# A change to a kernel

A Trainium2 kernel in raw Bass. Each change is traced through the code before it is run; then its result is given, and at the end why.

## The inputs

The reference program's inputs, by name, type and shape:

~~~text
L0_attn_x: float32 [1, 2048, 128]
L0_attn_phazor_init_re: float32 [128]
L0_attn_phazor_init_im: float32 [128]
L0_attn_phazor_angle: float32 [128]
L0_attn_ln_minus_ln_phazor_abs: float32 [128]
L0_attn_last_conv_re: float32 [128]
L0_attn_last_conv_im: float32 [128]
L0_attn_ln_phazor_scale: float32 [128]
L0_ffn_W_r: float32 [128, 128]
L0_ffn_W_k: float32 [128, 128]
L0_ffn_W_v: float32 [128, 128]
L0_ffn_mu_r: float32 [128]
L0_ffn_mu_k: float32 [128]
L1_attn_norm_g: float32 [128]
L1_attn_norm_b: float32 [128]
L1_attn_f_Win: float32 [512, 128]
L1_attn_f_convw: float32 [256, 1, 4]
L1_attn_f_convb: float32 [256]
L1_attn_f_Wx: float32 [40, 256]
L1_attn_f_Wdt: float32 [256, 8]
L1_attn_f_bdt: float32 [256]
L1_attn_f_Alog: float32 [256, 16]
L1_attn_f_D: float32 [256]
L1_attn_f_Wout: float32 [128, 256]
L1_attn_b_Win: float32 [512, 128]
L1_attn_b_convw: float32 [256, 1, 4]
L1_attn_b_convb: float32 [256]
L1_attn_b_Wx: float32 [40, 256]
L1_attn_b_Wdt: float32 [256, 8]
L1_attn_b_bdt: float32 [256]
L1_attn_b_Alog: float32 [256, 16]
L1_attn_b_D: float32 [256]
L1_attn_b_Wout: float32 [128, 256]
L1_ffn_ln1_g: float32 [128]
L1_ffn_ln1_b: float32 [128]
L1_ffn_ln2_g: float32 [128]
L1_ffn_ln2_b: float32 [128]
L1_ffn_wq: float32 [128, 128]
L1_ffn_bq: float32 [128]
L1_ffn_wk: float32 [128, 128]
L1_ffn_bk: float32 [128]
L1_ffn_wv: float32 [128, 128]
L1_ffn_bv: float32 [128]
L1_ffn_wo: float32 [128, 128]
L1_ffn_bo: float32 [128]
L1_ffn_gate_w: float32 [128, 8]
L1_ffn_gate_b: float32 [8]
L1_ffn_w1: float32 [8, 128, 512]
L1_ffn_b1: float32 [8, 512]
L1_ffn_w2: float32 [8, 512, 128]
L1_ffn_b2: float32 [8, 128]
~~~

## The kernel

This version passes the check below. Parts that the changes do not touch are left out, as marked.

~~~python
from contextlib import ExitStack
import numpy as np
import concourse.bass as bass
from concourse import mybir
F32 = mybir.dt.float32
BF16 = mybir.dt.bfloat16
I32 = mybir.dt.int32
U32 = mybir.dt.uint32
ALU = mybir.AluOpType
ACT = mybir.ActivationFunctionType
AX = mybir.AxisListType
P = 128
T = 2048
NT = T // P
CH = 512
NCH = T // CH
TPC = CH // P
EPS = 1e-5
TWO_PI = 2 * np.pi
SIN_SCALE = 6.283185
ROUND = 12582912.0
NH, HD = 16, 8
NE, NF = 8, 512
NFB = NF // P
NSLOT = NT + NE - 1
DI, NS, KC, DR = 256, 16, 4, 8
NB = DI // P
VECS = ["init_re", "init_im", "angle", "lnml", "lc_re", "lc_im", "ln_scale", "mu_r", "mu_k",
# ... lines 29 to 32 left out
VCOL = {n: i for i, n in enumerate(VECS)}
NV = len(VECS)
class Shared:
    def enter_sem(self, nc, name):
        handle = nc.alloc_semaphore(name=name)
        self.sems.append(handle)
        return handle
    def end_stage(self, nc):
        nc.clear_and_free_semaphores(self.sems)
        nc.all_engine_barrier()
        self.sems = []
def natural(dram):
    return dram.rearrange("o (i p) d -> p (o i) d", p=P)
def layer0_stage(nc, S, dr):
    with ExitStack() as ctx:
        def sb(name, shape, dt=F32):
            return ctx.enter_context(nc.sbuf_tensor(name, shape, dt))
        def sem(name):
            return S.enter_sem(nc, name)
        X = sb("l0_x", [P, NT, P])
        XN = S.v_all[:, :].rearrange("p (i d) -> p i d", i=NT)
# ... lines 54 to 74 left out
        W = sb("l0_w", [P, 3, P])
# ... lines 76 to 95 left out
        def V(name):
            return S.vec[:, VCOL[name]:VCOL[name] + 1]
# ... lines 98 to 133 left out
        def _(act):
            act.wait_ge(vec_in, 16)
            act.activation(decay, V("lnml"), ACT.Exp).then_inc(decay_ready, 1)
            act.wait_ge(decs_ready, 1)
            act.activation(r_abs, dec_s, ACT.Exp, scale=-1.0).then_inc(rabs_ready, 1)
            act.wait_ge(var_ready, 1)
            act.activation(lnv[:, :], w2v[:, :], ACT.Ln).then_inc(act_c, 1)
            act.wait_ge(act_c, 1)
            act.activation(rstd[:, :], lnv[:, :], ACT.Exp, scale=-0.5).then_inc(rstd_ready, 1)
            for c in range(NCH):
                act.wait_ge(xT_psum, c + 1)
                act.activation(xpad[:, 1 + c * CH:1 + (c + 1) * CH], banks[c][:, :], ACT.Copy).then_inc(xT_ready, 1)
            act.wait_ge(turn_ready, 1)
            act.activation(sinT[:, :], turns[:, :], ACT.Sin, scale=SIN_SCALE).then_inc(trig_ready, 1)
            act.wait_ge(turn_ready, 2)
            act.activation(cosT[:, :], whole[:, :], ACT.Sin, scale=SIN_SCALE).then_inc(trig_ready, 1)
            for c in range(NCH):
                act.wait_ge(proj_done, 2 * c + 1)
# ... lines 152 to 156 left out
            act.wait_ge(act_c, 2)
            act.activation(rstd[:, :], lnv[:, :], ACT.Exp, scale=-0.5).then_inc(rstd1_ready, 1)
            act.wait_ge(w2_ready, 1)
            act.activation(lnv[:, :], w2v[:, :], ACT.Ln).then_inc(act_c, 1)
            act.wait_ge(act_c, 3)
            act.activation(rstd2[:, :], lnv[:, :], ACT.Exp, scale=-0.5).then_inc(rstd2_ready, 1)
            for c in range(NCH):
                act.wait_ge(xh_psum, 2 * c + 1)
# ... lines 165 to 168 left out
        def _(dve):
            count = [0]
            def link(ins):
                count[0] += 1
                ins.then_inc(dve_c, 1)
                dve.wait_ge(dve_c, count[0])
# ... lines 175 to 243 left out
            for c in range(NCH):
                dve.wait_ge(back_done, c + 1)
                link(dve.tensor_tensor(X[:, TPC * c:TPC * (c + 1), :], X[:, TPC * c:TPC * (c + 1), :],
                                       banks[c][:, :].rearrange("p (i d) -> p i d", d=P), ALU.add))
                for i in range(TPC * c, TPC * (c + 1)):
                    last = dve.bn_stats(st6[:, i, :], X[:, i, :])
            link(last)
            for i in range(NT):
                last = dve.bn_aggr(mv[:, i, :], st6[:, i, :])
            link(last)
            dve.tensor_scalar(w2v[:, :], mv[:, :, 1], EPS, None, ALU.add).then_inc(var1_ready, 1)
            dve.wait_ge(rstd1_ready, 1)
            for i in range(NT):
                last = dve.tensor_scalar(S.xn1[:, i, :], X[:, i, :], mv[:, i, 0:1], rstd[:, i:i + 1],
                                         ALU.subtract, ALU.mult)
            link(dve.tensor_tensor(w2v[:, :], rstd[:, :], rstd[:, :], ALU.mult))
            link(dve.tensor_tensor(w2v[:, :], w2v[:, :], mv[:, :, 1], ALU.mult))
            link(dve.tensor_scalar(w2v[:, :], w2v[:, :], EPS, None, ALU.add))
            dve.sem_inc(w2_ready, 1)
            link(dve.tensor_tensor(S.res[:, :, :], X[:, :, :], S.xn1[:, :, :], ALU.add))
            dve.wait_ge(rstd2_ready, 1)
            for i in range(NT):
                dve.tensor_scalar(XN[:, i, :], S.xn1[:, i, :], rstd2[:, i:i + 1], None, ALU.mult).then_inc(xh_ready, 1)
        @block.tensor
        def _(pe):
            pe.wait_ge(ident_ready, 2)
            for i in range(NT):
                pe.wait_ge(xn_ready, i + 1)
                mm = pe.transpose(banks[i // TPC][:, P * (i % TPC):P * (i % TPC + 1)], XN[:, i, :], ident_w[:, :])
                if i % TPC == TPC - 1:
                    mm.then_inc(xT_psum, 1)
            pe.wait_ge(w_in, 16)
            pe.wait_ge(mixin_ready, 2)
            pe.wait_ge(xT_ready, NCH)
            def value(c):
                pe.wait_ge(sq_done, c + 1)
                if c >= 2:
                    pe.wait_ge(val_free, c - 1)
                pe.matmul(banks[4 + c % 2][:, :], W[:, 2, :], kact[:, c * CH:(c + 1) * CH],
                          start=True, stop=True).then_inc(val_done, 1)
            for c in range(NCH):
                if c >= 2:
                    pe.wait_ge(act_done, 2 * (c - 1))
                pe.matmul(banks[2 * (c % 2)][:, :], W[:, 0, :], xr[:, c * CH:(c + 1) * CH],
                          start=True, stop=True).then_inc(proj_done, 1)
                pe.matmul(banks[2 * (c % 2) + 1][:, :], W[:, 1, :], xk[:, c * CH:(c + 1) * CH],
                          start=True, stop=True).then_inc(proj_done, 1)
                if c >= 1:
                    value(c - 1)
            value(NCH - 1)
            pe.wait_ge(act_done, 2 * NCH)
            for c in range(NCH):
                pe.wait_ge(mix_ready, c + 1)
                for i in range(TPC * c, TPC * (c + 1)):
                    mm = pe.transpose(banks[c][:, P * (i % TPC):P * (i % TPC + 1)],
                                      s_mix[:, P * i:P * (i + 1)], ident_w[:, :])
                mm.then_inc(back_done, 1)
            pe.wait_ge(w2_ready, 1)
            for c in range(NCH):
                pe.wait_ge(xh_ready, TPC * (c + 1))
                for i in range(TPC):
                    mm = pe.transpose(banks[c][:, P * i:P * (i + 1)], XN[:, TPC * c + i, :], ident_w[:, :])
                mm.then_inc(xh_psum, 1)
                for i in range(TPC):
                    k = TPC - 1 - i
                    mm = pe.matmul(banks[4 + c][:, P * k:P * (k + 1)], XN[:, TPC * c + i, :], S.flip[:, :],
                                   start=True, stop=True)
                mm.then_inc(xh_psum, 1)
NG = 4
HG = NH // NG
DQ = 7 * HD
DM = DQ + 3
VW = 32
BC = 2 * NS
GC = 32
SP4 = P // GC
NQ = NS // SP4
NJ = P // GC
NTILE = (DI // GC) * NQ
NN = 2 * NCH
def front_stage(nc, S, dr):
    with ExitStack() as ctx:
        def sb(name, shape, dt=F32):
            return ctx.enter_context(nc.sbuf_tensor(name, shape, dt))
        def sem(name):
            return S.enter_sem(nc, name)
        NSTEP = NG * NCH
        NU = NSTEP * NT
        JOBS = 2 * TPC * NCH
        LEAD = 10
        NUS = 6
        ROWS = HG * TPC
        qs, ks = sb("at_qs", [P, 2, HG // 2 * T], BF16), sb("at_ks", [P, 2, HG // 2 * T], BF16)
        vg_all = sb("at_vg", [P, 2 * NT * HG * VW])
        vg = vg_all[:, :].rearrange("p (b i j c) -> p b i j c", b=2, i=NT, j=HG)
        hn, rem = vg_all[:, 0:T], vg_all[:, T:2 * T]
        probs_all = sb("at_probs", [P, 2 * 2 * 2 * CH])
        probs = probs_all[:, :].rearrange("p (b h t) -> p b h t", b=2, h=2)
        ones = sb("at_ones", [3, T], BF16)
        osb = sb("at_osb", [P, CH])
        mpart = sb("at_mpart", [P, 2, HG, TPC, NCH])
        mneg = sb("at_mneg", [P, HG, TPC])
        mrem = sb("at_mrem", [P, HG, TPC])
        m3 = sb("at_m3", [P, HG, 3, TPC], BF16)
        mrow = sb("at_mrow", [3 * ROWS, P], BF16)
        rden = sb("at_rden", [P, TPC, HG])
        xm, low = sb("mp_xm", [P, 2, KC - 1 + CH]), sb("mp_low", [P, 2, KC - 1 + CH])
        u, z = sb("mp_u", [P, NUS, NB, CH]), sb("mp_z", [P, 2, NB, CH])
        soft_dt = sb("mp_soft_dt", [P, 2 * 4 * NB * CH])
        soft, dt = (soft_dt[:, 4 * NB * CH * i:4 * NB * CH * (i + 1)].rearrange("p (m b t) -> p m b t", m=4, b=NB)
                    for i in range(2))
        parts = [t[:, :].bitcast(BF16)[:, 0:3 * T].rearrange("p (i t) -> p i t", i=3) for t in (probs_all, soft_dt)]
        bcx = sb("mp_bcx", [BC + DR, 2, CH])
        s_banks = [[S.banks[0], S.banks[1]], [S.banks[2], S.banks[3]]]
        s_pair = S.sc01, S.sc23
        o_bank, ring = S.banks[4], S.banks[5:8]
        prep = S.banks[0:4]
        hn_ready, qk_psum, f_ready, hi_ready = sem("ap_hn"), sem("ap_qk_psum"), sem("ap_f"), sem("ap_hi")
        rem_ready, parts_ready, v_psum, v_ready = sem("ap_rem"), sem("ap_parts"), sem("ap_v_psum"), sem("ap_v")
        ones_ready, ones_in, identb_ready = sem("ap_ones"), sem("ap_ones_in"), sem("ap_identb")
        stored = [sem("ap_stored_q"), sem("ap_stored_k")]
        loaded = [[sem(f"at_loaded{g}{jp}") for jp in range(HG // 2)] for g in range(NG)]
        mrow_in = sem("at_mrow_in")
        ring_full, ring_free = sem("at_ring_full"), sem("at_ring_free")
        neg_ready, split, m3_ready = sem("at_neg"), sem("at_split"), sem("at_m3")
        scores, probs_ready, weighed = sem("at_scores"), sem("at_probs_ready"), sem("at_weighed")
        vg_clear, vg_ready = sem("at_vg_clear"), sem("at_vg_ready")
        o_copied, rden_ready = sem("at_o_copied"), sem("at_rden_ready")
        taps_ready, xm_ready = sem("mp_taps"), sem("mp_xm")
        conv_begun, tap_done, conv_done, u_ready = sem("mp_conv_begun"), sem("mp_tap"), sem("mp_conv"), sem("mp_u_ready")
        prep_full, prep_free = sem("mp_full"), sem("mp_free")
        exp_ready, ln_ready, dt_ready, dtu_ready = sem("mp_exp"), sem("mp_ln"), sem("mp_dt"), sem("mp_dtu")
        z_st, bc_st = ([sem(f"mp_{n}_st{p}") for p in range(2)] for n in ("z", "bc"))
        dt_st = [sem(f"mp_dt_st{p}") for p in range(4)]
        u_st, dtu_st = [sem(f"mp_u_st{n}") for n in range(NN)], [sem(f"mp_dtu_st{n}") for n in range(NN)]
        late_in, consts, aexp_ready = sem("late_in"), sem("late_consts"), sem("late_aexp")
        block = ctx.enter_context(nc.Block())
        LOADS = 3 * 2 * 2
        MT_AT, OT_AT = 13, 3
        def V(name):
            return S.vec[:, VCOL[name]:VCOL[name] + 1]
        def cols(c):
            return slice(c * CH, (c + 1) * CH)
        def half(b, n):
            return slice(64 * b, 64 * b + n)
        def of_pair(jp, t0, n):
            return slice(jp * T + t0, jp * T + t0 + n)
        class Ring:
            def __init__(self):
                self.used = 0
            def take(self):
                self.used += 1
                return self.used - 1
        def pair_job(n):
            s, m = divmod(n, JOBS)
            jp, rest = divmod(m, TPC * NCH)
            i, kc = divmod(rest, NCH)
            return s, jp, i, kc
        def jobs_beside(u, half):
            n = JOBS + LEAD + 2 * u + half
            return [n] if n < NSTEP * JOBS else []
        rows_at, turned_at, uses = {0: 2 * JOBS + 1}, {}, 2 * (JOBS + LEAD) + 1
        for i in range(NU):
            s, kt = divmod(i, NT)
            uses += 2 * len(jobs_beside(i, 0))
            if s and kt == OT_AT:
                uses += 1
                turned_at[s - 1] = uses
            if s + 1 < NSTEP and kt == MT_AT:
                uses += 1
                rows_at[s + 1] = uses
            uses += 2 * len(jobs_beside(i, 1))
        def uz_of(p):
            return [(k, n, b) for n in (2 * p, 2 * p + 1) for k in "UZ" for b in range(NB)]
        def xd_of(p):
            return [("X", n) for n in (2 * p, 2 * p + 1)] + [("D", n, b) for n in (2 * p, 2 * p + 1) for b in range(NB)]
        NP = NN // 2
        STEPS = uz_of(0)
        for p in range(NP):
            STEPS += (uz_of(p + 1) if p + 1 < NP else []) + xd_of(p)
        USE = {key: i for i, key in enumerate(STEPS)}
        ALONE = 2 * len(uz_of(0))
        @block.sync
        def _(sp):
            def load(g, j):
                h, buf = HG * g + j, g % 2
                at = of_pair(j // 2, 0, T)
                for i, n in enumerate((3, 3, 1)):
                    rows = slice(64 * (j % 2) + 3 * HD * i, 64 * (j % 2) + 3 * HD * i + n * HD)
                    sp.dma_start(qs[rows, buf, at], S.qk_dram[0][i:i + 1, HD * h:HD * (h + 1), :].to_broadcast([n, HD, T]))\
                        .then_inc(loaded[g][j // 2], 16)
                    sp.dma_start(ks[rows, buf, at], S.qk_dram[1][0:n, HD * h:HD * (h + 1), :])\
                        .then_inc(loaded[g][j // 2], 16)
            def place_max(s):
                sp.wait_ge(ring_free, rows_at[s])
                g, c = divmod(s, NCH)
                for j in range(HG):
                    lo = 64 * (j % 2)
                    sp.dma_start(qs[lo + DQ:lo + DM, g % 2, of_pair(j // 2, c * CH, CH)]
                                 .rearrange("r (i p) -> r i p", p=P),
                                 mrow[3 * TPC * j:3 * TPC * (j + 1), :]).then_inc(mrow_in, 16)
            def rows_of(dram, n):
                return dram[n // NCH].rearrange("(b p) t -> p b t", p=P)[:, :, cols(n % NCH)]
            def store_uz(n):
                sp.wait_ge(prep_free, USE["U", n, NB - 1] + 1)
                sp.wait_ge(u_ready, n + 1)
                sp.dma_start(rows_of(S.u_d, n), u[:, n % NUS, :, :]).then_inc(u_st[n], 16)
                sp.wait_ge(prep_free, USE["Z", n, NB - 1] + 1)
                sp.dma_start(rows_of(S.z_d, n), z[:, n % 2, :, :]).then_inc(z_st[n % 2], 16)
            def store_bc(n):
                sp.wait_ge(prep_free, USE["X", n] + 1)
                sp.dma_start(S.bc_d[n // NCH][:, cols(n % NCH)], bcx[0:BC, n % 2, :]).then_inc(bc_st[n % 2], 16)
            def store_dt(n):
                sp.wait_ge(dt_ready, n + 1)
                sp.dma_start(rows_of(S.dt_d, n), dt[:, n % 4, :, :]).then_inc(dt_st[n % 4], 16)
            def store_dtu(n):
                sp.wait_ge(dtu_ready, n + 1)
                sp.dma_start(rows_of(S.dtu_d, n), u[:, n % NUS, :, :]).then_inc(dtu_st[n], 16)
            def both(store, p):
                store(2 * p)
                store(2 * p + 1)
            sp.wait_ge(ones_ready, 1)
            for buf in range(2):
                for lo in (0, 64):
                    sp.dma_start(ks[lo + DQ:lo + DM, buf, :].rearrange("r (h t) -> r h t", t=T),
                                 ones[0:3, :].unsqueeze(1).to_broadcast([3, HG // 2, T])).then_inc(ones_in, 16)
            for w in range(2):
                for c in range(NCH):
                    sp.wait_ge(parts_ready, NCH * w + c + 1)
                    sp.dma_start(S.qk_dram[w].rearrange("i f t -> f i t")[:, :, cols(c)], parts[w][:, :, cols(c)])\
                        .then_inc(stored[w], 16)
            both(store_uz, 0)
            for w in range(2):
                sp.wait_ge(stored[w], 16 * NCH)
            for j in range(HG):
                load(0, j)
            both(store_uz, 1)
            for p in range(2):
                both(store_bc, p)
                both(store_dt, p)
                both(store_dtu, p)
                both(store_uz, p + 2)
            place_max(0)
            for p in range(2, NP):
                both(store_bc, p)
                both(store_dt, p)
                both(store_dtu, p)
            for j in range(HG):
                load(1, j)
            for t, n in ((S.wo[:, :], "wo"), (S.gw[:, :], "gate_w"), (S.gb[:, :], "gate_b")):
                sp.dma_start(t, dr[n]).then_inc(late_in, 16)
            for d in range(2):
                sp.dma_start(S.aneg[:, d, :], dr["alog"][d]).then_inc(late_in, 16)
                sp.dma_start(S.w_out[:, d, :, :], dr["w_out"][d].rearrange("(b p) e -> p b e", p=P)).then_inc(late_in, 16)
            for s in range(1, NSTEP):
                place_max(s)
                g, c = divmod(s, NCH)
                if 1 <= g < NG - 1 and c < 2:
                    sp.wait_ge(scores, 2 * NT * NCH * g)
                    load(g + 1, 2 * c)
                    load(g + 1, 2 * c + 1)
            sp.wait_ge(mrow_in, 16 * HG * NSTEP)
            sp.wait_ge(ones_in, 16 * 4)
            sp.wait_ge(late_in, 16 * 7)
            for st in (u_st, z_st, bc_st, dt_st, dtu_st):
                for s in st:
                    sp.wait_ge(s, 16 * NN // len(st))
        @block.gpsimd
        def _(pool):
            def scaled_taps(d):
                pool.tensor_tensor(S.taps[:, d, :, :], S.taps[:, d, :, :],
                                   S.w_in[:, d, P:DI].unsqueeze(1).to_broadcast([P, KC, P]), ALU.mult).then_inc(taps_ready, 1)
            def scaled_input(n):
                pool.wait_ge(dt_ready, n + 1)
                pool.wait_ge(u_st[n], 16)
                pool.tensor_tensor(u[:, n % NUS, :, :], dt[:, n % 4, :, :], u[:, n % NUS, :, :], ALU.mult).then_inc(dtu_ready, 1)
            def values(g):
                if g == 0:
                    pool.wait_ge(v_ready, NCH)
                if g >= 2:
                    pool.wait_ge(weighed, NCH * NT * (g - 1))
                pool.tensor_copy(vg[:, g % 2, :, :, 0:HD],
                                 S.v[:, g, :, :].rearrange("p i (j d) -> p i j d", d=HD)).then_inc(vg_ready, 1)
            def split_max(s):
                pool.wait_ge(neg_ready, s + 1)
                if s:
                    pool.wait_ge(ring_free, rows_at[s - 1])
                pool.tensor_copy(m3[:, :, 0, :], mneg[:, :, :]).then_inc(split, 1)
                pool.wait_ge(split, 3 * s + 1)
                pool.tensor_tensor(mrem[:, :, :], mneg[:, :, :], m3[:, :, 0, :], ALU.subtract).then_inc(split, 1)
                pool.wait_ge(split, 3 * s + 2)
                pool.tensor_copy(m3[:, :, 1, :], mrem[:, :, :]).then_inc(split, 1)
                pool.wait_ge(split, 3 * s + 3)
                pool.tensor_tensor(m3[:, :, 2, :], mrem[:, :, :], m3[:, :, 1, :], ALU.subtract).then_inc(m3_ready, 1)
            pool.memset(ones[:, :], 1.0).then_inc(ones_ready, 1)
            scaled_taps(0)
# ... lines 540 to 551 left out
            for n in range(4, NN):
                scaled_input(n)
            pool.tensor_tensor(S.xn1[:, :, :], S.xn1[:, :, :], S.bo[:, :].unsqueeze(1).to_broadcast([P, NT, P]), ALU.add)\
                .then_inc(consts, 1)
            for d in range(2):
# ... lines 557 to 571 left out
        def _(act):
            def queries_keys(w, c):
                act.wait_ge(qk_psum, NCH * w + c + 1)
                if w:
                    act.wait_ge(parts_ready, c + 1)
                act.activation(rem[:, cols(c)], S.banks[4 * w + c], ACT.Identity, bias=V(("bq", "bk")[w])).then_inc(f_ready, 1)
                act.wait_ge(f_ready, NCH * w + c + 1)
                act.activation(parts[w][:, 0, cols(c)], rem[:, cols(c)], ACT.Copy).then_inc(hi_ready, 1)
# ... lines 580 to 610 left out
            def convolved(n):
                act.wait_ge(conv_done, n + 1)
                act.activation(u[:, n % NUS, 0, :], u[:, n % NUS, 0, :], ACT.Silu, bias=V(f"{'fb'[n // NCH]}_convb0")).then_inc(u_ready, 1)
            def softened(p):
                for n in (2 * p, 2 * p + 1):
                    act.wait_ge(prep_free, USE["D", n, NB - 1] + 1)
                    act.activation(soft[:, n % 4, :, :], soft[:, n % 4, :, :], ACT.Exp, scale=-1.0).then_inc(exp_ready, 1)
                for n in (2 * p, 2 * p + 1):
                    act.wait_ge(exp_ready, n + 1)
                    act.activation(soft[:, n % 4, :, :], soft[:, n % 4, :, :], ACT.Ln, bias=1.0).then_inc(ln_ready, 1)
            for w in range(2):
                for c in range(NCH):
                    queries_keys(w, c)
            for key in uz_of(0):
                empty(key)
            for p in range(NP):
                convolved(2 * p)
                convolved(2 * p + 1)
                for key in uz_of(p + 1) if p + 1 < NP else []:
                    empty(key)
                for key in xd_of(p):
                    empty(key)
                softened(p)
            for u_ in range(NU):
                s, kt = divmod(u_, NT)
                if u_ >= 2:
                    act.wait_ge(weighed, u_ - 1)
                for p in range(2):
                    act.wait_ge(scores, 2 * u_ + p + 1)
                    act.activation(probs[:, u_ % 2, p, :], s_pair[p], ACT.Exp, scale=float(HD) ** -0.5).then_inc(probs_ready, 1)
                if s and kt == 0:
                    act.wait_ge(weighed, u_)
                    if s >= 2:
                        act.wait_ge(ring_full, turned_at[s - 2])
                    act.activation(osb[:, :], o_bank, ACT.Copy).then_inc(o_copied, 1)
                if u_ == 2 * NT:
                    act.wait_ge(late_in, 16 * 7)
                    act.activation(S.aneg[:, :, :], S.aneg[:, :, :], ACT.Exp).then_inc(aexp_ready, 1)
            act.wait_ge(weighed, NU)
            act.wait_ge(ring_full, turned_at[NSTEP - 2])
            act.activation(osb[:, :], o_bank, ACT.Copy).then_inc(o_copied, 1)
        @block.vector
        def _(dve):
            r = Ring()
            def maxima(n):
                s, jp, i, kc = pair_job(n)
                for b in range(2):
                    x = r.take()
                    dve.wait_ge(ring_full, x + 1)
                    if s >= 2 and i == 0 and kc == 0:
                        dve.wait_ge(neg_ready, s - 1)
                    dve.reduce_max(mpart[:, s % 2, 2 * jp + b, i, kc:kc + 1], ring[x % 3], AX.X).then_inc(ring_free, 1)
                if n % JOBS == JOBS - 1:
                    dve.wait_ge(ring_free, r.used)
                    if s:
                        dve.wait_ge(m3_ready, s)
                    dve.tensor_reduce(mneg[:, :, :].rearrange("p j i -> p (j i)"),
                                      mpart[:, s % 2, :, :, :].rearrange("p j i c -> p (j i) c"),
                                      AX.X, ALU.max, negate=True).then_inc(neg_ready, 1)
            def place_rows(s):
                x = r.take()
                dve.wait_ge(ring_full, x + 1)
                if s:
                    dve.wait_ge(mrow_in, 16 * HG * s)
                dve.tensor_copy(mrow[:, :], ring[x % 3].bitcast(BF16)[0:3 * ROWS, 0:P]).then_inc(ring_free, 1)
            def norm_out(s):
                x = r.take()
                g, c = divmod(s, NCH)
                dve.wait_ge(ring_full, x + 1)
                turned = ring[x % 3].rearrange("p (i j c) -> p i j c", i=TPC, c=VW)
                if s:
                    dve.wait_ge(ring_free, turned_at[s - 1])
                dve.reciprocal(rden[:, :, :], turned[:, :, :, HD]).then_inc(rden_ready, 1)
                dve.wait_ge(rden_ready, s + 1)
                dve.tensor_tensor(S.v[:, g, TPC * c:TPC * (c + 1), :].rearrange("p i (j d) -> p i j d", d=HD),
                                  turned[:, :, :, 0:HD], rden[:, :, :].unsqueeze(3).to_broadcast([P, TPC, HG, HD]),
                                  ALU.mult).then_inc(ring_free, 1)
            def parts_of(w, c):
                n = NCH * w + c + 1
                dve.wait_ge(hi_ready, n)
                dve.tensor_tensor(rem[:, cols(c)], rem[:, cols(c)], parts[w][:, 0, cols(c)], ALU.subtract).then_inc(rem_ready, 1)
                dve.wait_ge(rem_ready, 2 * n - 1)
                dve.tensor_copy(parts[w][:, 1, cols(c)], rem[:, cols(c)]).then_inc(rem_ready, 1)
                dve.wait_ge(rem_ready, 2 * n)
                dve.tensor_tensor(parts[w][:, 2, cols(c)], rem[:, cols(c)], parts[w][:, 1, cols(c)], ALU.subtract).then_inc(parts_ready, 1)
            def normed_input(n):
                d, c = divmod(n, NCH)
                if n >= 2:
                    dve.wait_ge(prep_full, USE["Z", n - 2, NB - 1] + 1)
                if c == 0:
                    dve.memset(xm[:, n % 2, 0:KC - 1], 0.0)
                    out, src = xm[:, n % 2, KC - 1:], S.xh[:, d, cols(c)]
                else:
                    out, src = xm[:, n % 2, :], S.xh[:, d, c * CH - KC + 1:(c + 1) * CH]
                dve.tensor_scalar(out, src, V("norm_g"), V("norm_b"), ALU.mult, ALU.add).then_inc(xm_ready, 1)
            def convolve(n):
                d, c = divmod(n, NCH)
                x, to = low[:, n % 2, :], u[:, n % NUS, 0, :]
                if n >= NUS:
                    dve.wait_ge(dtu_st[n - NUS], 16)
                if n >= 2:
                    dve.wait_ge(conv_done, n - 1)
                if c == 0:
                    dve.memset(x[:, 0:KC - 1], 0.0).then_inc(conv_begun, 1)
                else:
                    dve.wait_ge(prep_free, USE["U", n - 1, 0] + 1)
                    dve.tensor_copy(x[:, 0:KC - 1], low[:, 1 - n % 2, CH:]).then_inc(conv_begun, 1)
                dve.wait_ge(prep_free, USE["U", n, 0] + 1)
                dve.wait_ge(conv_begun, n + 1)
                dve.tensor_scalar(to, x[:, 0:CH], V(f"{'fb'[d]}_tap0"), None, ALU.mult).then_inc(tap_done, 1)
                for i in range(1, KC):
                    dve.wait_ge(tap_done, (KC - 1) * n + i)
                    dve.scalar_tensor_tensor(to, x[:, i:i + CH], V(f"{'fb'[d]}_tap{i}"), to, ALU.mult, ALU.add)\
                        .then_inc(tap_done if i < KC - 1 else conv_done, 1)
            def softplus(n):
                dve.wait_ge(prep_free, USE["D", n, NB - 1] + 1)
                dve.wait_ge(ln_ready, n + 1)
                dve.tensor_tensor(dt[:, n % 4, :, :], dt[:, n % 4, :, :], soft[:, n % 4, :, :], ALU.add).then_inc(dt_ready, 1)
            for c in range(NCH):
                dve.tensor_scalar(hn[:, cols(c)], S.xh[:, 0, cols(c)], V("ln1_g"), V("ln1_b"), ALU.mult, ALU.add).then_inc(hn_ready, 1)
            normed_input(0)
            normed_input(1)
            for w in range(2):
                for c in range(NCH):
                    parts_of(w, c)
            for c in range(NCH):
                dve.wait_ge(v_psum, c + 1)
                dve.tensor_tensor(S.v[:, :, TPC * c:TPC * (c + 1), :],
                                  S.banks[4 + c].rearrange("p (i g d) -> p g i d", i=TPC, g=NG),
                                  S.bv[:, :].rearrange("p (g d) -> p g d", g=NG).unsqueeze(2).to_broadcast([P, NG, TPC, HG * HD]),
                                  ALU.add).then_inc(v_ready, 1)
            convolve(0)
            normed_input(2)
            normed_input(3)
            convolve(1)
            dve.tensor_copy(S.identb[:, :], S.ident[:, :]).then_inc(identb_ready, 1)
            convolve(2)
            normed_input(4)
            normed_input(5)
            convolve(3)
            for n in range(JOBS + LEAD):
                maxima(n)
                if n == 10:
                    softplus(0)
                    softplus(1)
                if n == 14:
                    normed_input(6)
                    normed_input(7)
                if n == 23:
                    softplus(2)
                    softplus(3)
                if n == JOBS - 1:
                    place_rows(0)
                if n in (12, 16, 26, 30):
                    convolve({12: 4, 16: 5, 26: 6, 30: 7}[n])
                if n == 36:
                    softplus(4)
                    softplus(5)
            for u_ in range(NU):
                s, kt = divmod(u_, NT)
                for n in jobs_beside(u_, 0):
                    maxima(n)
                if s and kt == OT_AT:
                    norm_out(s - 1)
                if s + 1 < NSTEP and kt == MT_AT:
                    place_rows(s + 1)
                for n in jobs_beside(u_, 1):
                    maxima(n)
                if u_ == 1:
                    softplus(6)
                    softplus(7)
            norm_out(NSTEP - 1)
        @block.tensor
        def _(pe):
            r = Ring()
            def step(key):
                k, n = key[:2]
                d, x = n // NCH, USE[key]
                out = prep[x % 4]
                if x < 4:
                    pe.wait_ge(f_ready, x + 1)
                else:
                    pe.wait_ge(prep_free, x - 3)
                if k == "U" and key[2] == 0:
                    pe.wait_ge(xm_ready, n + 1)
                    mm = pe.matmul(out, S.w_in[:, d, 0:P], xm[:, n % 2, KC - 1:], start=True, stop=True)
                elif k == "U":
                    pe.wait_ge(taps_ready, d + 1)
                    pe.wait_ge(xm_ready, n + 1)
                    for i in range(KC):
                        mm = pe.matmul(out, S.taps[:, d, i, :], xm[:, n % 2, i:i + CH],
                                       start=(i == 0), stop=(i == KC - 1))
                elif k == "Z":
                    b = key[2]
                    mm = pe.matmul(out, S.w_in[:, d, DI + P * b:DI + P * (b + 1)], xm[:, n % 2, KC - 1:], start=True, stop=True)
                elif k == "X":
                    pe.wait_ge(prep_free, USE["U", n, NB - 1] + 1)
                    pe.wait_ge(u_ready, n + 1)
                    for b in range(NB):
                        mm = pe.matmul(out[0:BC + DR, :], S.w_x[:, d, b, :], u[:, n % NUS, b, :], start=(b == 0), stop=(b == NB - 1))
                else:
                    b = key[2]
                    pe.wait_ge(prep_free, USE["X", n] + 1)
                    mm = pe.matmul(out, S.w_dt[BC:BC + DR, d, P * b:P * (b + 1)], bcx[BC:BC + DR, n % 2, :], start=True, stop=True)
                mm.then_inc(prep_full, 1)
            def maxima(n):
                s, jp, i, kc = pair_job(n)
                g, c = divmod(s, NCH)
                buf = g % 2
                x, y = r.take(), r.take()
                if c == 0 and i == 0 and kc == 0:
                    pe.wait_ge(loaded[g][jp], 16 * LOADS)
                if y < 3:
                    pe.wait_ge(v_ready, NCH)
                else:
                    pe.wait_ge(ring_free, y - 2)
                for b, z_ in enumerate((x, y)):
                    pe.matmul(ring[z_ % 3], qs[half(b, DQ), buf, of_pair(jp, c * CH + i * P, P)],
                              ks[half(b, DQ), buf, of_pair(jp, kc * CH, CH)], start=True, stop=True).then_inc(ring_full, 1)
            def turn_max(s):
                x = r.take()
                pe.wait_ge(m3_ready, s + 1)
                pe.wait_ge(identb_ready, 1)
                pe.wait_ge(ring_free, x - 2)
                pe.transpose(ring[x % 3].bitcast(BF16)[0:3 * ROWS, 0:P], m3[:, :, :, :].rearrange("p j r i -> p (j r i)"),
                             S.identb[:, :]).then_inc(ring_full, 1)
            def turn_out(s):
                x = r.take()
                pe.wait_ge(o_copied, s + 1)
                pe.wait_ge(ring_free, x - 2)
                for i in range(TPC):
                    mm = pe.transpose(ring[x % 3][:, P * i:P * (i + 1)], osb[:, P * i:P * (i + 1)], S.ident[:, :])
                mm.then_inc(ring_full, 1)
            def score(u_, p):
                s, kt = divmod(u_, NT)
                g, c = divmod(s, NCH)
                if u_:
                    pe.wait_ge(probs_ready, 2 * u_ + p - 1)
                else:
                    pe.wait_ge(prep_free, len(STEPS))
                    pe.wait_ge(ones_in, 16 * 4)
                for b in range(2):
                    mm = pe.matmul(s_banks[p][b], ks[half(b, DM), g % 2, of_pair(p, kt * P, P)],
                                   qs[half(b, DM), g % 2, of_pair(p, c * CH, CH)], start=True, stop=True)
                mm.then_inc(scores, 1)
            def weigh(u_):
                s, kt = divmod(u_, NT)
                g = s // NCH
                if kt == 0:
                    if s:
                        pe.wait_ge(o_copied, s)
                    pe.wait_ge(vg_ready, g + 1)
                pe.wait_ge(probs_ready, 2 * u_ + 2)
                for j in range(HG):
                    mm = pe.matmul(o_bank[VW * j:VW * (j + 1), :], vg[:, g % 2, kt, j, :],
                                   probs[:, u_ % 2, j // 2, CH * (j % 2):CH * (j % 2 + 1)],
                                   start=(kt == 0), stop=(kt == NT - 1), tile_position=(0, VW * j))
                mm.then_inc(weighed, 1)
            for w in range(2):
                for c in range(NCH):
                    if w == 0:
                        pe.wait_ge(hn_ready, c + 1)
                    pe.matmul(S.banks[4 * w + c], S.w_qkv[:, w, :], hn[:, cols(c)], start=True, stop=True).then_inc(qk_psum, 1)
            for key in STEPS[:4]:
                step(key)
            for c in range(NCH):
                pe.wait_ge(f_ready, NCH + c + 1)
                for i in range(TPC):
                    t = TPC * c + i
                    mm = pe.matmul(S.banks[4 + c][:, P * i:P * (i + 1)], hn[:, P * t:P * (t + 1)], S.w_qkv[:, 2, :],
                                   start=True, stop=True)
# ... lines 882 to 909 left out
def tail_stage(nc, S, dr):
    with ExitStack() as ctx:
        def sb(n, shape, dt=F32):
            return ctx.enter_context(nc.sbuf_tensor(f"t_{n}", shape, dt))
        def sem(n):
            return S.enter_sem(nc, f"t_{n}")
        PB = NQ * NJ
        PC = NB * PB
        NK = NN * PC
        NR = NK // NJ
        ND, NI, NHP, NBC = 4, 4, 3, 5
        W, NX = 4, 4
        XT = -(-NSLOT // NX)
        FIRST_SLOT = 17
        GATHER = 46
        SCATTER = 10
        def at(k):
            i, rest = divmod(k, PB)
            return (i,) + divmod(rest, NJ)
        def on_pool(k):
            r, j = divmod(k, NJ)
            return not SCATTER <= r < SCATTER + 4 and not GATHER <= r < GATHER + 4 and (j == 0 or j == 2 and r % 4 == 1)
# ... lines 932 to 937 left out
        def chunk_at(r, shift):
            n, rest = divmod(r - shift, 8)
            return n if r >= 0 and rest == 0 and 0 <= n < NN else None
        def slot_at(r, shift):
            s = r - FIRST_SLOT - shift
            return s if 0 <= s < NSLOT else None
# ... lines 944 to 964 left out
        USE = {key: x for x, key in enumerate(ordered)}
# ... lines 966 to 986 left out
        before, every, first = sb("before", [P, P]), sb("every", [P, P]), sb("first", [P, NE, NT])
# ... lines 988 to 994 left out
        oin, oT = x[:, 0:NT, :], y[:, 0:NT, :].rearrange("p i d -> p (i d)")
        xn = moved = S.xn1
        x_dram, y_dram = (nc.dram_tensor(f"t_{n}", [NSLOT * P, P], F32).ap() for n in ("rows", "done"))
        decay, y_bank, ring = S.banks[0:ND], S.banks[ND], S.banks[ND + 1:8]
        R = len(ring)
# ... lines 1000 to 1015 left out
        def V(n):
            return S.vec[:, VCOL[n]:VCOL[n] + 1]
        def cols(c):
            return slice(c * CH, (c + 1) * CH)
        def bank(*key):
            return ring[USE[key] % R]
# ... lines 1022 to 1056 left out
            def load_rows(n):
                if n == 0:
                    sp.wait_ge(scattered, 16 * NT)
                part = slice(XT * n, min(XT * (n + 1), NSLOT))
                sp.dma_start(x[:, part, :], x_dram.rearrange("(s p) d -> p s d", p=P)[:, part, :]).then_inc(x_in[n], 16)
# ... lines 1062 to 1073 left out
            def store_result(s):
                sp.wait_ge(emptied["act"], EMPTIED[USE["Y", s]][1])
                sp.dma_start(y_dram[P * s:P * (s + 1), :], y[:, s, :]).then_inc(y_st, 16)
# ... lines 1077 to 1111 left out
            def scatter(i):
                if i == 0:
                    pool.wait_ge(zeroed, 16)
                    pool.wait_ge(pos_ready, 1)
                pool.indirect_dma_start(x_dram, bass.IndirectOffsetOnAxis(ap=pos[:, i:i + 1], axis=0),
                                        xn[:, i, :], None).then_inc(scattered, 16)
            def gather(i):
                if i == 0:
                    pool.wait_ge(y_st, 16 * NSLOT)
                    pool.wait_ge(scattered, 16 * NT)
                pool.indirect_dma_start(moved[:, i, :], None, y_dram,
                                        bass.IndirectOffsetOnAxis(ap=pos[:, i:i + 1], axis=0)).then_inc(gathered[i // TPC], 16)
            def weigh(k):
                if k < 0 or not on_pool(k):
                    return
                i, q, j = at(k)
                r = k // NJ
                pool.wait_ge(scanned, k + 1)
                if r >= 2:
                    pool.wait_ge(summed, r - 1)
                pool.tensor_tensor(hc[:, r % 2, j, :], hp[:, by_pool[k] % NHP, :], cs[:, (NQ * (i // NB) + q) % NBC, :],
                                   ALU.mult).then_inc(pool_weighed, 1)
# ... lines 1134 to 1152 left out
        def _(act):
            def full(*key):
                act.wait_ge(side_full, USE[key] + 1)
            def normed(c):
                full("N", c)
                act.activation(hn2[:, c, :], bank("N", c), ACT.Identity, bias=V("ln2_b"), scale=V("ln2_g"))\
                    .then_inc(emptied["act"], 1)
            def turned(s):
                full("T", s)
                if s >= 2:
                    act.wait_ge(side_full, USE["H", s - 2] + 1)
                act.activation(xT[:, s % 2, :], bank("T", s)[:, 0:P], ACT.Identity, bias=V("ln2_b"), scale=V("ln2_g"))\
                    .then_inc(emptied["act"], 1)
            def hidden(s):
                full("H", s)
                if s >= 2:
                    act.wait_ge(side_full, USE["Y", s - 2] + 1)
                for f in range(NFB):
                    ins = act.activation(mid[:, s % 2, f, :], bank("H", s)[:, P * f:P * (f + 1)], ACT.Relu,
                                         bias=b1[:, s % W, f:f + 1])
                ins.then_inc(emptied["act"], 1)
            def result(s):
                full("Y", s)
                act.activation(y[:, s, :], bank("Y", s)[:, 0:P], ACT.Copy).then_inc(emptied["act"], 1)
            def backward_out(n):
                full("O", n)
                if n > NCH:
                    act.wait_ge(side_full, USE["F", n - 1] + 1)
                act.activation(nat[:, :], bank("O", n), ACT.Copy).then_inc(emptied["act"], 1)
            def spread_decay(k):
# ... lines 1183 to 1193 left out
                m = NQ * (NJ * b + j) + q
                act.activation(decay[k % ND], dts[:, i % 2, j, :], ACT.Exp, scale=S.aneg[:, n // NCH, m:m + 1])\
                    .then_inc(decay_ready, 1)
            def keep(k):
                if k < 0 or k // PC % NCH == NCH - 1:
                    return
                if on_pool(k):
                    act.wait_ge(scanned, k + 1)
                    h = hp[:, by_pool[k] % NHP, :]
                else:
                    act.wait_ge(dve_weighed, by_dve[k] + 1)
                    h = decay[k % ND]
                act.activation(last[:, k % PC:k % PC + 1], h[:, CH - 1:CH], ACT.Copy).then_inc(kept, 1)
# ... lines 1207 to 1209 left out
            for k in range(NK):
# ... lines 1211 to 1227 left out
                if k == 2:
                    act.wait_ge(var_ready, 1)
                    act.activation(lnv[:, :], lnv[:, :], ACT.Ln).then_inc(act_c, 1)
                    act.wait_ge(act_c, 1)
                    act.activation(rstd[:, :], lnv[:, :], ACT.Exp, scale=-0.5).then_inc(rstd_ready, 1)
            backward_out(NN - 1)
        @block.vector
        def _(dve):
            links = [0]
            def link(ins):
                links[0] += 1
                ins.then_inc(dve_c, 1)
                dve.wait_ge(dve_c, links[0])
            res_free = []
            def add_to(r, what):
                return dve.tensor_tensor(r, r, what, ALU.add)
            def added_before():
                for sem_, n in res_free[-1:]:
                    dve.wait_ge(sem_, n)
            def logits(c):
                dve.wait_ge(side_full, USE["L", c] + 1)
                dve.tensor_tensor(lg[:, TPC * c:TPC * (c + 1), :],
                                  bank("L", c)[:, 0:TPC * NE].rearrange("p (i e) -> p i e", e=NE),
                                  S.gb[:, :].unsqueeze(1).to_broadcast([P, TPC, NE]), ALU.add).then_inc(emptied["dve"], 1)
            def choose():
                dve.wait_ge(emptied["dve"], EMPTIED[USE["L", NCH - 1]][1])
                link(dve.tensor_reduce(top[:, :], lg[:, :, :], AX.X, ALU.max))
                link(dve.tensor_tensor(pick[:, :, :], lg[:, :, :], top[:, :].unsqueeze(2).to_broadcast([P, NT, NE]),
                                       ALU.is_ge))
                link(dve.tensor_tensor(pick[:, :, :], pick[:, :, :], prio[:, :].unsqueeze(1).to_broadcast([P, NT, NE]),
                                       ALU.mult))
                link(dve.tensor_reduce(top[:, :], pick[:, :, :], AX.X, ALU.max))
                dve.tensor_tensor(oh[:, :, :], pick[:, :, :].rearrange("p i e -> p e i"),
                                  top[:, :].unsqueeze(1).to_broadcast([P, NE, NT]), ALU.is_equal).then_inc(oh_ready, 1)
# ... lines 1262 to 1273 left out
            def place_tokens():
                link(dve.tensor_tensor(starts[:, :], ends[:, :], tiles[:, :], ALU.subtract))
                link(dve.tensor_scalar(starts[:, :], starts[:, :], float(P), None, ALU.mult))
                dve.wait_ge(emptied["dve"], EMPTIED[USE["C",]][1])
                link(dve.tensor_tensor(rank[:, :, :], rank[:, :, :], starts[:, :].unsqueeze(2).to_broadcast([P, NE, NT]), ALU.add))
                link(dve.tensor_tensor(rank[:, :, :], rank[:, :, :], oh[:, :, :], ALU.mult))
                link(dve.tensor_reduce(posf[:, :], rank[:, :, :].rearrange("p e i -> p i e"), AX.X, ALU.add))
                dve.tensor_copy(pos[:, :], posf[:, :]).then_inc(pos_ready, 1)
            def experts_of_tiles():
                link(dve.tensor_tensor(passed[:, :, :], ends[:, :].unsqueeze(1).to_broadcast([P, NSLOT, NE]),
                                       slots[:, :].unsqueeze(2).to_broadcast([P, NSLOT, NE]), ALU.is_le))
                link(dve.tensor_reduce(eidf[:, :], passed[:, :, :], AX.X, ALU.add))
                link(dve.tensor_scalar(eidf[:, :], eidf[:, :], float(NE - 1), None, ALU.min))
                dve.tensor_copy(eid[:, :], eidf[:, :]).then_inc(eid_ready, 1)
# ... lines 1288 to 1299 left out
            def gate(i):
                n, b = divmod(i, NB)
                dve.wait_ge(summed, NQ * (i + 1))
                dve.wait_ge(uz_in[i % 2], 16 * 2 * (i // 2 + 1))
                if b == 0 and n >= 2:
                    dve.wait_ge(side_full, USE["O", n - 2] + 1)
                dve.tensor_tensor(gated[:, n % 2, b, :], uz[:, i % 2, 1, :], y_bank, ALU.mult).then_inc(y_free, 1)
            def forward_out(n):
                dve.wait_ge(side_full, USE["O", n] + 1)
                added_before()
                add_to(S.res[:, TPC * n:TPC * (n + 1), :], bank("O", n).rearrange("p (i d) -> p i d", d=P))\
                    .then_inc(emptied["dve"], 1)
                res_free.append((emptied["dve"], EMPTIED[USE["O", n]][1]))
            def backward_out(n):
                dve.wait_ge(side_full, USE["F", n] + 1)
                added_before()
                for i in range(TPC):
                    t = NT - 1 - (TPC * (n - NCH) + i)
                    ins = add_to(S.res[:, t, :], bank("F", n)[:, P * i:P * (i + 1)])
                ins.then_inc(emptied["dve"], 1)
                res_free.append((emptied["dve"], EMPTIED[USE["F", n]][1]))
            def standardize(c):
                dve.wait_ge(rstd_ready, 1)
                dve.wait_ge(res_c, c + 1)
                for i in range(TPC * c, TPC * (c + 1)):
                    dve.tensor_scalar(xn[:, i, :], S.xn1[:, i, :], mv[:, i, 0:1], rstd[:, i:i + 1],
                                      ALU.subtract, ALU.mult).then_inc(xn_ready, 1)
            def attended_out(c):
                add_to(S.res[:, TPC * c:TPC * (c + 1), :], S.xn1[:, TPC * c:TPC * (c + 1), :]).then_inc(res_c, 1)
                res_free.append((res_c, c + 1))
            def experts_out(c):
                dve.wait_ge(gathered[c], 16 * TPC)
                added_before()
                add_to(S.res[:, TPC * c:TPC * (c + 1), :], moved[:, TPC * c:TPC * (c + 1), :]).then_inc(res_c, 1)
                res_free.append((res_c, NCH + c + 1))
            for c in range(NCH):
# ... lines 1336 to 1341 left out
            for c in range(NCH):
                x2 = S.xn1[:, TPC * c:TPC * (c + 1), :]
                dve.wait_ge(o_done, c + 1)
                add_to(x2, S.banks[4 + c].rearrange("p (i d) -> p i d", d=P)).then_inc(o_added, 1)
                dve.wait_ge(o_added, c + 1)
                for i in range(TPC * c, TPC * (c + 1)):
                    ins = dve.bn_stats(st6[:, i, :], S.xn1[:, i, :])
            link(ins)
            for i in range(NT):
# ... lines 1351 to 1395 left out
            def take(*key):
                x = USE[key]
                if x < R:
                    pe.wait_ge(o_added, NCH)
                else:
                    who, n = EMPTIED[x - R]
                    pe.wait_ge(emptied[who], n)
                return ring[x % R]
            def turn_normed(c):
                out = take("N", c)
                pe.wait_ge(xn_ready, TPC * (c + 1))
                for i in range(TPC):
                    mm = pe.transpose(out[:, P * i:P * (i + 1)], xn[:, TPC * c + i, :], S.ident[:, :])
                mm.then_inc(side_full, 1)
            def logits(c):
                out = take("L", c)
                pe.wait_ge(emptied["act"], EMPTIED[USE["N", c]][1])
                for i in range(TPC):
                    mm = pe.matmul(out[:, NE * i:NE * (i + 1)], hn2[:, c, P * i:P * (i + 1)], S.gw[:, :], start=True, stop=True)
                mm.then_inc(side_full, 1)
            def count_chosen():
                out = take("C")
                chosen = oh[:, :, :].rearrange("p e i -> p (e i)")
                pe.wait_ge(pool_c, 7)
                pe.wait_ge(oh_ready, 1)
                pe.matmul(out[:, 0:NE * NT], before[:, :], chosen, start=True, stop=True)
                pe.matmul(out[:, NE * NT:2 * NE * NT], every[:, :], chosen, start=True, stop=True).then_inc(side_full, 1)
            def turn_rows(s):
                out = take("T", s)
                pe.wait_ge(x_in[s // XT], 16)
                pe.transpose(out[:, 0:P], x[:, s, :], S.ident[:, :]).then_inc(side_full, 1)
            def hidden(s):
                out = take("H", s)
                pe.wait_ge(emptied["act"], EMPTIED[USE["T", s]][1])
                pe.wait_ge(w_ld[s % W], 16 * 4 * (s // W + 1))
                for f in range(NFB):
                    mm = pe.matmul(out[:, P * f:P * (f + 1)], w1[:, s % W, P * f:P * (f + 1)], xT[:, s % 2, :],
                                   start=True, stop=True)
                mm.then_inc(side_full, 1)
            def result(s):
                out = take("Y", s)
                pe.wait_ge(emptied["act"], EMPTIED[USE["H", s]][1])
                pe.matmul(out[:, 0:P], every[0:1, :], b2[:, s % W, :], start=True, stop=False)
                for f in range(NFB):
                    mm = pe.matmul(out[:, 0:P], mid[:, s % 2, f, :], w2[:, s % W, f, :], start=False, stop=(f == NFB - 1))
                mm.then_inc(side_full, 1)
            def project_out(n):
                out = take("O", n)
                pe.wait_ge(y_free, NB * (n + 1))
                for i in range(TPC):
                    for b in range(NB):
                        mm = pe.matmul(out[:, P * i:P * (i + 1)], gated[:, n % 2, b, P * i:P * (i + 1)], S.w_out[:, n // NCH, b, :],
                                       start=(b == 0), stop=(b == NB - 1))
                mm.then_inc(side_full, 1)
            def flip(n):
                out = take("F", n)
                pe.wait_ge(emptied["act"], EMPTIED[USE["O", n]][1])
                pe.matmul(out, S.flip[:, :], nat[:, :], start=True, stop=True).then_inc(side_full, 1)
# ... lines 1454 to 1504 left out
def build(nc, dr, out):
    with ExitStack() as ctx:
        S = Shared()
        S.sems = []
        S.ident = ctx.enter_context(nc.sbuf_tensor("ident", [P, P], F32))
        S.flip = ctx.enter_context(nc.sbuf_tensor("flip", [P, P], F32))
        S.vec = ctx.enter_context(nc.sbuf_tensor("vec", [P, NV], F32))
        S.res = ctx.enter_context(nc.sbuf_tensor("res", [P, NT, P], F32))
        S.xn1 = ctx.enter_context(nc.sbuf_tensor("xn1", [P, NT, P], F32))
        psum = ctx.enter_context(nc.psum_tensor("psum", [P, 8 * CH], F32))
        S.psum = psum
        S.banks = [psum[:, i * CH:(i + 1) * CH] for i in range(8)]
        S.sc01, S.sc23 = psum[:, 0:2 * CH], psum[:, 2 * CH:4 * CH]
        def sb(level, n, shape, dt=F32):
            return level.enter_context(nc.sbuf_tensor(n, shape, dt))
        S.v_all = sb(ctx, "at_v", [P, T])
        S.v = S.v_all[:, :].rearrange("p (g i d) -> p g i d", g=NG, i=NT)
        S.identb = sb(ctx, "identb", [P, P], BF16)
        S.wo, S.bo, S.gw, S.gb = sb(ctx, "wo", [P, P]), sb(ctx, "bo", [P, P]), sb(ctx, "gw", [P, NE]), sb(ctx, "gb", [P, NE])
        S.aneg, S.w_out = sb(ctx, "aneg", [P, 2, NTILE]), sb(ctx, "w_out", [P, 2, NB, P])
        S.diag, S.stack = sb(ctx, "diag", [P, 2, NB, P]), sb(ctx, "stack", [P, GC])
        S.qk_dram = [nc.dram_tensor(f"{n}_parts", [3, P, T], BF16).ap() for n in "qk"]
        S.dt_d, S.dtu_d, S.u_d, S.z_d = (nc.dram_tensor(f"mp_{n}_d", [2, DI, T], F32).ap() for n in ("dt", "dtu", "u", "z"))
        S.bc_d = nc.dram_tensor("mp_bc_d", [2, BC, T], F32).ap()
# ... lines 1529 to 1539 left out
        with nc.semaphore("out_done") as out_done, nc.Block() as block:
            @block.sync
            def _(sp):
                sp.dma_start(natural(out), S.res[:, :, :]).then_inc(out_done, 16)
                sp.wait_ge(out_done, 16)
def pack(inputs):
# ... lines 1546 to 1582 left out
def kernel(**inputs):
    import concourse.bacc as bacc
    from concourse.bass_utils import run_bass_kernel_spmd
    nc = bacc.Bacc("TRN2", target_bir_lowering=False, num_devices=1)
    arrays = pack(inputs)
    dr = {k: nc.dram_tensor(f"in_{k}", v.shape, mybir.dt.from_np(v.dtype), kind="ExternalInput").ap()
          for k, v in arrays.items()}
    out = nc.dram_tensor("out_0", (1, T, P), F32, kind="ExternalOutput").ap()
    build(nc, dr, out)
    r = run_bass_kernel_spmd(nc, [{f"in_{k}": v for k, v in arrays.items()}], core_ids=[0])
    return r.results[0]["out_0"]
~~~

## The check

Each version is built for the chip and then run in the instruction-level simulator with its race detector on. The run must end, and the outputs must be finite and agree with the reference within bounds. A version can fail by a data race, a semaphore race, a deadlock, NaN or inf, wrong values, a read of memory that it has not written, or a refusal by the build. The simulator fills memory that was never written with NaN and refuses most reads of bytes that still belong to an earlier tile.

## Change 1, to the kernel above

~~~diff
--- before.py
+++ after.py
@@ -743,6 +743,7 @@
             normed_input(2)
             normed_input(3)
             convolve(1)
+            dve.tensor_tensor_reduce(out=mrem[:,:,:], in0=mpart[:,0,:,:,0], in1=mpart[:,0,:,:,1], scale=1.0, scalar=-1e30, op0=ALU.add, op1=ALU.max, accum_out=rden[:,0,0:1])
             dve.tensor_copy(S.identb[:, :], S.ident[:, :]).then_inc(identb_ready, 1)
             convolve(2)
             normed_input(4)
~~~

### Trace

1. There is one hunk, in the front stage's vector block, between `convolve(1)` and the copy into `S.identb`. It adds one `dve.tensor_tensor_reduce`. The output is `mrem[:,:,:]`. The inputs are `mpart[:,0,:,:,0]` and `mpart[:,0,:,:,1]`. The accumulator output is `rden[:,0,0:1]`. `op0` is add, `op1` is max, `scale` is 1.0 and `scalar` is -1e30. It has no `then_inc` and no wait. No buffer, bank or semaphore is added.

2. Shapes and memory. `mpart` is `[P, 2, HG, TPC, NCH]`, which is [128, 2, 4, 4, 4] in F32. Fixing the second axis at 0 and the last at 0 or 1 gives [128, 4, 4] with an inner step of 4 elements. `mrem` is `[P, HG, TPC]`, also [128, 4, 4]. `rden[:,0,0:1]` is [128, 1] of [128, 4, 4]. All are F32 in SBUF and start at partition 0, so both SBUF inputs lie in the same start quadrant. The indices stay in bounds. The vector engine may read two SBUF tensors. The Trainium skill does not say how this particular builder call checks its arguments, so no refusal can be derived from the printed lines.

3. Who writes `mpart` before this read? The only printed writer is `dve.reduce_max(mpart[:, s % 2, 2 * jp + b, i, kc:kc + 1], ring[x % 3], AX.X)` inside the vector block's `maxima(n)`. Its first call is in `for n in range(JOBS + LEAD)`. With TPC = 4 and NCH = 4, JOBS = 32, so that loop runs n = 0 to 41.

4. Vector queue order up to the new line is: four `hn` scalings, `normed_input(0)` and `(1)`, eight `parts_of`, four value additions into `S.v`, `convolve(0)`, `normed_input(2)` and `(3)`, `convolve(1)`, then the new instruction. The `maxima` loop comes later, after `convolve(2)`, `normed_input(4)`, `normed_input(5)` and `convolve(3)`. None of the earlier calls writes `mpart`: they touch `hn`, `xm`, `rem`, `parts`, `S.v`, `low` and `u`.

5. Loop by hand: n = 0 gives s, jp, i, kc = 0, 0, 0, 0 and writes `mpart[:, 0, 0:2, 0, 0]`. n = 1 writes kc = 1. n = 16 starts jp = 1 and writes heads 2 and 3. n = 31 finishes slice 0. All 16 elements of each of the two new inputs are first written by these jobs, every one of them later in the same queue. At the new line none of the 32 values read per partition has been produced.

6. Could another view or engine fill those bytes? `mpart` has its own `sb("at_mpart", ...)` and no printed line makes an alias of it. `vg_all`, `probs_all` and `soft_dt` are carved into views, but `mpart` is not. Lines 540 to 551, 557 to 571 and 580 to 610 are left out, so a hidden write cannot be excluded. The printed consumer, `tensor_reduce(mneg..., mpart[:, s % 2, ...])`, needs only the `reduce_max` results and gives no reason for a clear. The bytes could physically hold a freed tensor of `layer0_stage`, whose stack has closed. That would be another tensor's data, not data written under the name `mpart`.

7. Does the result of the read matter? `mrem` is fully rewritten by the pool's `tensor_tensor(mrem[:, :, :], mneg..., m3[:, :, 0, :], ALU.subtract)` before `m3[:, :, 1, :]` is taken from it. `rden` is fully rewritten by `dve.reciprocal(rden[:, :, :], ...)` in `norm_out(s)` before its multiply. Garbage or NaN therefore would not reach the output, so neither wrong values nor an output NaN follows.

8. Is the missing increment a race? The pool's first `mrem` write waits `neg_ready` at 1, raised by the vector reduction after job 31. Before it the vector engine passes `wait_ge(ring_free, r.used)` and `wait_ge(conv_done, ...)`, met by its own later instructions. The skill's page on PSUM calls the VectorE queue strict FIFO, and several held instructions lie between. The `rden` rewrite and the later `reduce_max` over `mpart` come on the same queue behind `convolve(2)`, whose `wait_ge(tap_done, ...)` is met by the engine's own increments after the new line. The new instruction reads nothing its predecessor `convolve(1)` writes, and the following `identb` copy touches neither `mrem` nor `rden`. No semaphore count changes, so no deadlock or semaphore race arises.

9. Weighing. The one fault the printed lines show is the read of `mpart` slice 0 before any of its elements exist, and it is certain on every schedule. The overwrites in step 7 protect the output but not the read itself. The forecast is a refusal for reading memory not written by this version. What lowers certainty is stale but written bytes from the earlier stage being accepted, or the builder rejecting the call first.

Verdict before the run: it reads memory that it has not written, or goes out of bounds (chance of passing: 17 in 100).

### Result

The version read memory that it had not written, or went out of bounds.

~~~text
RuntimeError: Attempt to read data for sbuf tensor at_mpart (id: 56) accessed memory that's potentially conflicting with
  - l0_pim (line 49, 
~~~

## Trying a fix

Step 5 found it. The reader is `at_mpart` (id 56); `l0_pim` is the closed stage's tensor, and line 49 its `sb` helper. The message is cut after that. The read must follow the 64 `reduce_max` writes of slice 0, yet precede `neg_ready`, which frees `mrem` for the pool.

~~~diff
--- before.py
+++ after.py
@@ -365,4 +365,5 @@
         loaded = [[sem(f"at_loaded{g}{jp}") for jp in range(HG // 2)] for g in range(NG)]
         mrow_in = sem("at_mrow_in")
+        pair_max = sem("at_pair_max")
         ring_full, ring_free = sem("at_ring_full"), sem("at_ring_free")
         neg_ready, split, m3_ready = sem("at_neg"), sem("at_split"), sem("at_m3")
@@ -663,4 +664,7 @@
                 if n % JOBS == JOBS - 1:
                     dve.wait_ge(ring_free, r.used)
+                    if s == 0:
+                        dve.tensor_tensor_reduce(out=mrem[:,:,:], in0=mpart[:,0,:,:,0], in1=mpart[:,0,:,:,1], scale=1.0, scalar=-1e30, op0=ALU.add, op1=ALU.max, accum_out=rden[:,0,0:1]).then_inc(pair_max, 1)
+                        dve.wait_ge(pair_max, 1)
                     if s:
                         dve.wait_ge(m3_ready, s)
@@ -744,5 +748,4 @@
             normed_input(3)
             convolve(1)
-            dve.tensor_tensor_reduce(out=mrem[:,:,:], in0=mpart[:,0,:,:,0], in1=mpart[:,0,:,:,1], scale=1.0, scalar=-1e30, op0=ALU.add, op1=ALU.max, accum_out=rden[:,0,0:1])
             dve.tensor_copy(S.identb[:, :], S.ident[:, :]).then_inc(identb_ready, 1)
             convolve(2)
~~~

After job 31, `ring_free` at 64 proves slice 0 complete. The wait on `pair_max` then orders the new read and both writes before `neg_ready`, hence before the pool's `mrem`, the later `reduce_max` and the `rden` rewrite. One semaphore is added and no old count moves. The remaining risk is a second fault in the instruction itself, such as its accumulator or three-dimensional operands, which the refused read hid. Chance of passing: 85 in 100.

The patched version passed the check.

The pass confirms the cure: after `dve.wait_ge(ring_free, r.used)` the added instruction takes real maxima, and its call and operands raise no second fault. The patched version was not run on a chip. The change gives up its early place before the `S.identb` copy, and the first negating reduction now waits for `pair_max`. The run did not test whether that wait alone is needed. The printed lines show no other early read of `mpart`.

Two sentences before that run need correction. `at_mpart` is the tensor that was read; the reader is the added `tensor_tensor_reduce`. Its inputs take 32 of the 64 maxima of slice 0, those with `kc` 0 and 1, and job 29 writes the last of them, so the read need not follow all 64 writes.

## Why change 1 failed

The deciding rule is the check's own: most reads of bytes that still belong to an earlier tensor are refused. Before the change the printed reader, the negating `tensor_reduce`, kept to it because the `reduce_max` writes of its slice come earlier in the same queue; `dve.wait_ge(ring_free, r.used)` orders it after them for the race detector.

By the printed code a chip would compute a meaningless value from old bytes and drop it, since `mrem` and `rden` are rewritten before use. So only the checker objects, though this was not run on a chip.

The trace in hindsight. The forecast was right, by the right cause. Steps 3 to 5 decided it, and their writer, queue order and job count hold. Step 8 says "several held instructions lie between". The code does not show that: a held instruction needs a change of start quadrant or a pointer scalar in another one, and the printed operands there start at partition 0.
The result settles the doubts of steps 2 and 9: the builder accepted the call, and the old bytes were refused. Step 6 rested on left-out lines for hidden writers; its guess of a `layer0_stage` tensor fits the message.

To carry over. When an added instruction reads a stage-local scratch buffer, find the writes to that buffer, direct or through a view of it, that are to supply the bytes read, and check that each is ordered before the new line, by a wait or an explicit drain where the queue alone does not order it. A result that is overwritten later does not excuse the read from the check.
